# Context attention, product-key expert retrieval, then latent cross-attention with softmax

A Trainium2 kernel in raw Bass, and a series of changes to it. Each change is traced through the code, then its result is given.

The kernel runs three phases in turn: `attend_context` over B = 8 batches, `retrieve_experts` over blocks of R = 256 rows, and `attend_latents` over the batches again. In each phase every engine has its own program, with hardware `Fori` loops for the steady part and straight code at the ends. SP issues most of the DMAs, PE the matmuls and transposes into PSUM banks, Act the copies and table functions, DVE the statistics and selections, and Pool the masks, splits and reciprocal roots. Semaphores wrapped in `Signal` order the engines: `at(i, k)` gives the count for step k of turn i, and Pool adds each nonzero `start` once before the work. A `Chain` counts an engine's own dependent steps on a semaphore of its own.

## The inputs

The reference program's inputs, by name, type and shape:

~~~text
x: float32 [8, 512, 256]
ctx_1024: float32 [8, 64, 256]
L0_ffn_gamma: float32 [256]
L0_ffn_beta: float32 [256]
L0_ffn_w_q: float32 [2048, 256]
L0_ffn_keys: float32 [8, 64, 2, 128]
L0_ffn_key_in: float32 [4096, 256]
L0_ffn_key_out: float32 [4096, 256]
L1_xattn_ln_media_w: float32 [256]
L1_xattn_ln_media_b: float32 [256]
L1_xattn_ln_lat_w: float32 [256]
L1_xattn_ln_lat_b: float32 [256]
L1_xattn_Wq: float32 [256, 512]
L1_xattn_Wk: float32 [256, 512]
L1_xattn_Wv: float32 [256, 512]
L1_xattn_Wout: float32 [512, 256]
L1_ffn_weight: float32 [256, 256]
~~~

## The kernel

This version passes the check below. Parts that the changes do not touch are left out, as marked.

~~~python
import concourse.bass as bass
from concourse import mybir
from contextlib import ExitStack
F32 = mybir.dt.float32
F32R = mybir.dt.float32r
BF16 = mybir.dt.bfloat16
U32 = mybir.dt.uint32
ALU = mybir.AluOpType
ACT = mybir.ActivationFunctionType
AXX = mybir.AxisListType.X
P = 128
EPS = 1e-5
PICK_HALF = 32
class Signal:
    def __init__(self, sem, per, start=0):
        self.sem, self.per, self.start = sem, per, start
    def at(self, i, k):
        return i * self.per + (self.start + k)
class Chain:
    def __init__(self, eng, sem, base=0):
        self.eng, self.sem, self.base, self.n = eng, sem, base, 0
    def link(self, ins):
        ins.then_inc(self.sem, 1)
        self.n += 1
        return self.n
    def wait(self, k=None):
        self.eng.wait_ge(self.sem, self.base + (self.n if k is None else k))
    def wait_apart(self, passed):
        wait_apart(self.eng, self.sem, self.base + self.n, passed)
# ... lines 30 to 33 left out
def wait_apart(eng, sem, value, passed):
    eng.wait_ge(sem, value)
    eng.sem_inc(passed, 1)
def attend_context(nc, x, ctx, x1_dram, xt_dram, cst):
    B, N, D = x.shape
    S = ctx.shape[1]
    T, C = N // P, D // P
    PAIRS = D // 32
    SLICE = cst["key_rows"].shape[1] // B
    ident, neghalf, bn_out = cst["ident"], cst["neghalf"], cst["bn"]
    own = ExitStack()
    with own:
        def sb(name, shape, dt=F32):
            return own.enter_context(nc.sbuf_tensor(name, shape, dt))
        def two(name, shape, dt=F32):
            return [sb(f"{name}{p}", shape, dt) for p in range(2)]
        def sig(name, per=0, start=0):
            return Signal(own.enter_context(nc.semaphore(name)), per, start)
        bank = [own.enter_context(nc.psum_tensor(f"a_bank{i}", [P, 512], F32)) for i in range(8)]
# ... lines 53 to 89 left out
        def steps(eng, step):
            step(0, 0, True, True, False)
            with eng.Fori(0, (B - 4) // 2) as i:
                step(2 * i + 1, 1, True, True, True)
                step(2 * i + 2, 0, True, True, True)
            step(B - 3, 1, True, True, True)
            step(B - 2, 0, True, False, True)
            step(B - 1, 1, False, False, True)
        def at_batch(dram, b):
            return dram[bass.ds(b, 1), :, :].rearrange("a (t p) d -> p (a t) d", p=P)
        @block.sync
        def _(sp):
            def load_a(b):
                sp.wait_ge(rows_done.sem, rows_done.at(b, 0))
                sp.dma_start(xa[:, :, :], at_batch(x, b)).then_inc(xa_in.sem, 16)
            load_a(0)
            sp.dma_start(ctx_rows[:, :, :], ctx.rearrange("b s d -> (b s) d")
                         .rearrange("(t p) d -> p t d", p=P)).then_inc(ctx_in.sem, 16)
            for half in range(2):
                sp.dma_start(ctx_twice[64 * half:64 * half + 64, :, :],
                             ctx.rearrange("b s d -> s b d")).then_inc(ctx_in.sem, 16)
            load_a(1)
            for k, name in enumerate(("gamma", "beta")):
                sp.dma_start(gamma_beta[:, k, :], cst[name].rearrange("(c p) -> p c", p=P),
                             allow_slow_non_contiguous=True).then_inc(gb_in.sem, 16)
            def step(b, p, front, ahead, back):
                sp.wait_ge(x1_done.sem, x1_done.at(b, 0))
                sp.dma_start(xr[:, :, :], at_batch(x, b)).then_inc(xr_in.sem, 16)
                if ahead:
                    load_a(b + 2)
                for dst, src in ((cst["key_rows"], cst["key_in"]), (cst["key_up"], cst["key_out"])):
                    sp.dma_start(dst[:, bass.ds(b * SLICE, SLICE), :],
                                 src.rearrange("(u v) d -> u v d", u=P)[:, bass.ds(b * SLICE, SLICE), :]).then_inc(tables_in.sem, 16)
                if not back:
                    for dst, src in cst["key_loads"]:
                        sp.dma_start(dst, src).then_inc(tables_in.sem, 16)
                sp.wait_ge(x1_done.sem, x1_done.at(b, 2))
                sp.dma_start(at_batch(x1_dram, b), x1[:, :, :]).then_inc(x1_kept.sem, 16)
            steps(sp, step)
            sp.wait_ge(tables_in.sem, 16 * (2 * B + len(cst["key_loads"])))
            sp.wait_ge(x1_kept.sem, x1_kept.at(B, 0))
        @block.gpsimd
        def _(pool):
            setup = Chain(pool, consts.sem)
            setup.link(pool.memset(ident[:, :], 0.0))
            setup.link(pool.memset(mask_k[:, :], 1.0))
            setup.link(pool.memset(neghalf[:, :], -0.5))
            setup.link(pool.memset(mask_v[:, :, :, :], 0.0))
            setup.wait()
            setup.link(pool.affine_select(out=ident[:, :], in_=ident[:, :], compare_op=ALU.not_equal, fill=1.0,
                                          base=0, pattern=[[-1, P]], channel_multiplier=1))
            setup.link(pool.affine_select(out=mask_k[:, :], in_=mask_k[:, :], compare_op=ALU.is_ge, fill=0.0,
                                          base=0, pattern=[[-16, 8]], channel_multiplier=1))
            for half in range(2):
                setup.wait()
                setup.link(pool.memset(mask_v[64 * half:64 * half + 64, :, half, :], 1.0))
            setup.wait()
            setup.link(pool.affine_select(out=mask_k[:, :], in_=mask_k[:, :], compare_op=ALU.is_ge, fill=0.0,
                                          base=15, pattern=[[16, 8]], channel_multiplier=-1))
            setup.wait()
            for s in (rows_done, score_done, silu_done, value_done, attn_done, x1_done, bn_taken, x1_kept, xt_kept):
                pool.sem_inc(s.sem, s.start)
            def rsqrt(var, rs, b, which, chain):
                wait_apart(pool, var.sem, var.at(b, 1), passed.sem)
                chain.link(pool.tensor_scalar(var_eps[which][:, :], mean_var[which][:, :, 1], EPS, None, ALU.add))
                chain.wait()
                pool.tensor_tensor(rstd[which][:, :], var_eps[which][:, :], neghalf[:, 0:T], ALU.pow).then_inc(rs.sem, 1)
            def spread_keys(b, p, c, chain):
                if c == 0:
                    pool.wait_ge(score_done.sem, score_done.at(b, 0 - PAIRS))
                else:
                    chain.wait()
                chain.link(pool.tensor_tensor(keys_f[:, :, :],
                                              ctx_t[:, c, bass.ds(b * S, S)].unsqueeze(1).to_broadcast([P, 8, S]),
                                              mask_k[:, :].unsqueeze(2).to_broadcast([P, 8, S]), ALU.mult))
                chain.wait_apart(passed.sem)
                chain.link(pool.tensor_copy(keys_hi[p][:, c, :, :], keys_f[:, :, :]))
                chain.wait()
                last = pool.tensor_tensor(keys_lo[p][:, c, :, :], keys_f[:, :, :],
                                          keys_hi[p][:, c, :, :].bitcast(F32), ALU.subtract)
                if c < C - 1:
                    chain.link(last)
                else:
                    last.then_inc(keys_ready.sem, 1)
                    pool.wait_ge(keys_ready.sem, keys_ready.at(b, 1))
            def spread_values(b, p):
                pool.wait_ge(value_done.sem, value_done.at(b, 0 - C))
                pool.tensor_tensor(vals[p][:, :], ctx_twice[:, bass.ds(b, 1), :].rearrange("p a d -> p (a d)"),
                                   mask_v[:, :, :, :].rearrange("p a b c -> p (a b c)"), ALU.mult).then_inc(vals_ready.sem, 1)
            def spread_ahead(b, p, chain):
                spread_keys(b, p, 0, chain)
                rsqrt(var_x, rs_x, b, 0, chain)
                for c in range(1, C):
                    spread_keys(b, p, c, chain)
            first = Chain(pool, pool_own.sem)
            rsqrt(var_x, rs_x, 0, 0, first)
            pool.wait_ge(ctx_in.sem, 48)
            pool.wait_ge(ctx_ev.sem, C)
            for c in range(C):
                spread_keys(0, 0, c, first)
            spread_values(0, 0)
            spread_ahead(1, 1, first)
            spread_values(1, 1)
            AHEAD = 6
            assert first.n == 2 * AHEAD, first.n
            def step(b, p, front, ahead, back):
                ahead_before = AHEAD * (b if not isinstance(b, int) else min(b, B - 2))
                chain = Chain(pool, pool_own.sem, ahead_before + b + 2 * AHEAD)
                if ahead:
                    spread_ahead(b + 2, p, chain)
                rsqrt(var_1, rs_1, b, 1, chain)
                if ahead:
                    spread_values(b + 2, p)
                assert chain.n == (AHEAD + 1 if ahead else 1), chain.n
            steps(pool, step)
            pool.wait_ge(bn_var.sem, 1)
            pool.tensor_scalar(bn_ve[:, :], bn_mv[:, :, 1], EPS, None, ALU.add).then_inc(bn_rs_ready.sem, 1)
            pool.wait_ge(bn_rs_ready.sem, 1)
            pool.tensor_tensor(bn_rs[:, :], bn_ve[:, :], neghalf[:, 0:C], ALU.pow).then_inc(bn_rs_ready.sem, 1)
        @block.tensor
        def _(pe):
            pe.wait_ge(consts.sem, 9)
            pe.wait_ge(ctx_in.sem, 48)
            for c in range(C):
                for t in range(B * S // P):
                    last = pe.transpose(trans[c][:, t * P:(t + 1) * P], ctx_rows[:, t, c * P:(c + 1) * P], ident[:, :])
                last.then_inc(ctx_tr.sem, 1)
            pe.wait_ge(ctx_ev.sem, C)
            def front(b, p):
                pe.wait_ge(rows_done.sem, rows_done.at(b, 1))
# ... lines 220 to 227 left out
                for g in range(PAIRS):
# ... lines 229 to 232 left out
                    three_pass(pe, score[g % 2][:, :], w_hi, w_lo, q_hi[:, c, :], q_lo[:, c, :],
                               True, True).then_inc(score_done.sem, 1)
            def values(b, p):
                pe.wait_ge(silu_done.sem, silu_done.at(b, PAIRS))
# ... lines 237 to 259 left out
            def step(b, p, has_front, ahead, has_back):
                if has_front:
                    front(b + 1, 1 - p)
                if has_back:
                    back(b - 1)
                values(b, p)
# ... lines 266 to 269 left out
        def _(act):
            for c in range(C):
                act.wait_ge(ctx_tr.sem, c + 1)
                act.activation(ctx_t[:, c, :], trans[c][:, :], ACT.Copy).then_inc(ctx_ev.sem, 1)
            def front(b, p):
                for c in range(C):
                    act.wait_ge(front_tr.sem, front_tr.at(b, c + 1))
                    act.activation(q_hi[:, c, :], trans[c][:, :], ACT.Copy).then_inc(q_hi_done.sem, 1)
                for g in range(PAIRS):
                    act.wait_ge(score_done.sem, score_done.at(b, g + 1))
                    act.activation(acts[p][:, g, :], score[g % 2][:, :], ACT.Silu).then_inc(silu_done.sem, 1)
            def back(b):
                act.wait_ge(xt_kept.sem, xt_kept.at(b, 0))
                for c in range(C):
                    act.wait_ge(last_tr.sem, last_tr.at(b, c + 1))
                    act.activation(xt[:, c, :], trans[c][:, :], ACT.Copy).then_inc(xt_done.sem, 1)
                act.wait_ge(xt_done.sem, xt_done.at(b, C))
                act.dma_start(xt_dram[:, :, bass.ds(b * N, N)].rearrange("c p n -> p c n"), xt[:, :, :]).then_inc(xt_kept.sem, 16)
            def step(b, p, has_front, ahead, has_back):
                if has_front:
                    front(b + 1, 1 - p)
                if has_back:
                    back(b - 1)
                for c in range(C):
                    act.wait_ge(value_done.sem, value_done.at(b, c + 1))
                    act.activation(attn_t[:, c, :], value[c][:, :], ACT.Copy).then_inc(attn_done.sem, 1)
            front(0, 0)
            steps(act, step)
            back(B - 1)
            act.wait_ge(xt_kept.sem, xt_kept.at(B, 0))
        @block.vector
        def _(dve):
# ... lines 302 to 314 left out
            def front_moments(b, chain):
                dve.wait_ge(xa_in.sem, xa_in.at(b, 16))
                moments(chain, xa, 0).then_inc(var_x.sem, 1)
            def front_rows(b):
                dve.wait_ge(rs_x.sem, rs_x.at(b, 1))
                dve.wait_ge(var_x.sem, var_x.at(b, 1))
                normalise(rows, xa, 0).then_inc(rows_done.sem, 1)
            def queries_low(b):
# ... lines 323 to 331 left out
            def step(b, p, has_front, ahead, has_back):
# ... lines 333 to 352 left out
                normalise(rows1, x1, 1).then_inc(rows1_done.sem, 1)
            first = Chain(dve, dve_own.sem)
            front_moments(0, first)
            front_rows(0)
            queries_low(0)
            front_moments(1, first)
            front_rows(1)
            queries_low(1)
# ... lines 361 to 367 left out
            dve.wait_ge(gb_in.sem, 32)
            dve.tensor_tensor(bn_out[:, 0, :], bn_rs[:, :], gamma_beta[:, 0, :], ALU.mult).then_inc(bn_done.sem, 1)
            dve.wait_ge(bn_done.sem, 1)
            dve.tensor_tensor(bn_tmp[:, :], bn_mv[:, :, 0], bn_out[:, 0, :], ALU.mult).then_inc(bn_done.sem, 1)
            dve.wait_ge(bn_done.sem, 2)
            dve.tensor_tensor(bn_out[:, 1, :], gamma_beta[:, 1, :], bn_tmp[:, :], ALU.subtract).then_inc(bn_done.sem, 1)
            dve.wait_ge(bn_done.sem, 3)
def retrieve_experts(nc, xt_dram, x1_dram, w_q, keys, x2_dram, cst):
    H, K, _, KD = keys.shape
    E, D = cst["key_in"].shape
    N = x1_dram.shape[0]
    C, NV, R, T = D // P, E // P, 2 * P, 2
    BLOCKS = N // R
    TOP = 8
    PICKS = H * TOP
    HALF = PICK_HALF
    ident, bn = cst["ident"], cst["bn"]
    own = ExitStack()
    with own:
        def sb(name, shape, dt=F32):
            return own.enter_context(nc.sbuf_tensor(name, shape, dt))
        def sig(name, per=0, start=0):
            return Signal(own.enter_context(nc.semaphore(name)), per, start)
        bank = [own.enter_context(nc.psum_tensor(f"b_bank{i}", [P, 512], F32)) for i in range(8)]
        down_b, up_b, sim_b, tr_b = bank[0:2], bank[4], bank[5:7], bank[7]
        w_b = bank[2:4] + down_b
        key_hi = sb("b_key_hi", [P, C, NV, P], F32R)
        key_lo = sb("b_key_lo", [P, C, NV, P], F32R)
        key_up, gated = cst["key_up"], cst["key_rows"]
        score_w = sb("b_score_w", [P, C, 2 * H * K])
        hot_u = cst["hot_u"]
        hot_v = [sb(f"b_hot_v{h}", [P, NV, HALF], BF16) for h in range(2)]
        weigh_v = [cst["weigh_v0"], sb("b_weigh_v1", [P, 3, 2, NV, HALF], BF16)]
        ramp = sb("b_ramp", [P, P, 4], BF16)
        ramp8 = sb("b_ramp8", [P, TOP])
# ... lines 403 to 439 left out
        DVE_FIRST, DVE_TURN = 17, 30
        POOL_TILE = 7
# ... lines 442 to 447 left out
        def _(sp):
            def load_x(j):
                sp.wait_ge(xl_ready.sem, xl_ready.at(j, 0))
                sp.wait_ge(xn_ready.sem, xn_ready.at(j, 0))
                sp.dma_start(x_raw[:, :, :], xt_view[:, :, bass.ds(j * R, R)]).then_inc(raw_in.sem, 16)
            def rows_through(j, ahead):
                sp.wait_ge(kept.sem, kept.at(j, 0))
                sp.dma_start(x_rows[:, :, :], x1_dram[bass.ds(j * R, R), :].rearrange("(t p) d -> p t d", p=P)) \
                    .then_inc(rows_in.sem, 16)
                for t in range(T):
                    sp.wait_ge(x2_done.sem, x2_done.at(j, t + 1))
                    sp.dma_start(x2_dram[bass.ds(j * R + t * P, P), :], x_rows[:, t, :]).then_inc(kept.sem, 16)
                    if ahead and t == 0:
                        load_x(j + 2)
            load_x(0)
            load_x(1)
            with sp.Fori(0, BLOCKS - 2) as i:
                rows_through(i, True)
            rows_through(BLOCKS - 2, False)
            rows_through(BLOCKS - 1, False)
            sp.wait_ge(kept.sem, kept.at(BLOCKS, 0))
        @block.gpsimd
        def _(pool):
            pool.iota(ramp[:, :, :], [[1, P], [0, 4]], channel_multiplier=0,
                      allow_small_or_imprecise_dtypes=True).then_inc(consts.sem, 1)
            pool.iota(ramp8[:, :], [[1, TOP]], channel_multiplier=0,
                      allow_small_or_imprecise_dtypes=True).then_inc(consts.sem, 1)
            pool.wait_ge(consts.sem, 2)
            for s in (xn_ready, xl_ready, sims_done, topk_read, map_done, w_done, h_done, gelu_done, x2_done, kept):
                pool.sem_inc(s.sem, s.start)
            pool.memset(weigh_v[1][:, :, :, :, :], 0.0).then_inc(zeroed.sem, 1)
            pool.wait_ge(s_dve.sem, 1)
            pool.memset(weigh_v[0][:, :, :, :, :], 0.0).then_inc(zeroed.sem, 1)
            def place_picks(j, t, chain):
                wait_apart(pool, topk_done.sem, topk_done.at(j, t + 1), passed.sem)
                chain.link(pool.tensor_copy(coords_f[:, :, :], coords[:, :, :]))
                chain.link(pool.tensor_copy(at_f[:, :, :, :], best_at[:, :, :, :]))
                for a in range(2):
                    chain.wait()
                    hits = hit[:, a, :, :, :].rearrange("p h k i -> p (h k) i")
                    chain.link(pool.tensor_tensor(hits, coords_f[:, a, :].unsqueeze(2).to_broadcast([P, PICKS, TOP]),
                                                  ramp8[:, :].unsqueeze(1).to_broadcast([P, PICKS, TOP]), ALU.subtract))
                    chain.wait_apart(passed.sem)
                    chain.link(pool.tensor_scalar(hits, hits, 0.0, None, ALU.is_equal))
                    chain.wait()
                    last = pool.tensor_tensor(hit[:, a, :, :, :], hit[:, a, :, :, :],
                                              at_f[:, a, :, :].unsqueeze(2).to_broadcast([P, H, TOP, TOP]), ALU.mult)
                    if a == 0:
                        chain.link(last)
                last.then_inc(map_done.sem, 1)
            def split_low(j):
                pool.wait_ge(xh_ready.sem, xh_ready.at(j, 1))
                pool.tensor_tensor(x_lo[:, :, :], x_raw[:, :, :], x_hi[:, :, :].bitcast(F32), ALU.subtract) \
                    .then_inc(xl_ready.sem, 1)
            def prepare(j):
                chain = Chain(pool, pool_own.sem, j * (2 * POOL_TILE))
                place_picks(j, 0, chain)
                if not isinstance(j, int):
                    split_low(j)
                place_picks(j, 1, chain)
                assert chain.n == 2 * POOL_TILE, chain.n
            split_low(0)
            prepare(0)
            with pool.Fori(0, BLOCKS - 1) as i:
                prepare(i + 1)
        @block.tensor
        def _(pe):
            for a in range(2):
                for t in range(4):
                    last = pe.transpose(bank[a][:, t * P:(t + 1) * P], keys_rows[:, t, a * KD:(a + 1) * KD], ident[:, :])
                last.then_inc(s_tr.sem, 1)
            pe.wait_ge(s_act.sem, 2)
            for a in range(2):
                for c in range(C):
                    for h in range(H):
                        last = pe.matmul(bank[2 + 2 * a + c][:, h * K:(h + 1) * K], wq_all[a][:, h, c * P:(c + 1) * P],
                                         keys_t[:, a, h * K:(h + 1) * K], start=True, stop=True)
                    last.then_inc(s_tr.sem, 1)
            n = 0
            for c in range(C):
                for v in range(0, NV, 4):
                    b = (6 + n % 4) % 8
                    if n >= 4:
                        pe.wait_ge(s_act.sem, 6 + n - 3)
                        pe.wait_ge(s_dve.sem, 1 + n - 3)
                    for k in range(4):
                        last = pe.transpose(bank[b][:, k * P:(k + 1) * P], setup_rows[:, v + k, c * P:(c + 1) * P], ident[:, :])
                    last.then_inc(s_tr.sem, 1)
                    n += 1
            pe.wait_ge(s_act.sem, 6 + n)
            pe.wait_ge(s_dve.sem, 1 + n)
            def scores(j, t):
                if t == 0:
                    pe.wait_ge(xn_ready.sem, xn_ready.at(j, 1))
                pe.wait_ge(topk_read.sem, topk_read.at(j, t + 1 - 1))
                for a in range(2):
                    for c in range(C):
                        last = pe.matmul(sim_b[a][:, :], x_norm[:, c, t * P:(t + 1) * P],
                                         score_w[:, c, a * H * K:(a + 1) * H * K], start=(c == 0), stop=(c == C - 1))
                last.then_inc(sims_done.sem, 1)
            def down(j, groups=range(NV // 2)):
                pe.wait_ge(xl_ready.sem, xl_ready.at(j, 1))
                for g in groups:
                    pe.wait_ge(gelu_done.sem, gelu_done.at(j, g + 1 - 2))
                    for v in (2 * g, 2 * g + 1):
                        o = down_b[g % 2][:, (v % 2) * R:(v % 2 + 1) * R]
                        for c in range(C):
                            last = three_pass(pe, o, key_hi[:, c, v, :], key_lo[:, c, v, :], x_hi[:, c, :], x_lo[:, c, :],
                                              c == 0, c == C - 1)
                    last.then_inc(down_done.sem, 1)
            def turn_picks(j, t):
                pe.wait_ge(cat_ready.sem, cat_ready.at(j, t + 1))
                for k in range(3):
                    last = pe.transpose(tr_b[:, k * P:(k + 1) * P], cat[:, k, :, :].rearrange("p a b -> p (a b)"), ident[:, :])
                last.then_inc(tr_done.sem, 1)
            def weights(j, t):
                for q in range(8):
                    h = q // 4
                    if q % 4 == 0:
                        pe.wait_ge(gen_ready.sem, gen_ready.at(j, 2 * t + h + 1))
                    if t == 0 and q == 2:
                        pe.wait_ge(gelu_done.sem, gelu_done.at(j, NV // 2))
                    pe.wait_ge(h_done.sem, h_done.at(j, 8 * t + q + 1 - 4))
                    for mm in range(8):
                        m = (q % 4) * 8 + mm
                        for k in range(3):
                            last = pe.matmul(w_b[q % 4][:, mm * 64:(mm + 1) * 64], hot_u[h][:, :, m],
                                             weigh_v[h][:, k, :, :, m].rearrange("p r v -> p (r v)"),
                                             start=(k == 0), stop=(k == 2))
                    last.then_inc(w_done.sem, 1)
            def up(j, t):
                pe.wait_ge(h_done.sem, h_done.at(j, 8 * t + 8))
                pe.wait_ge(x2_done.sem, x2_done.at(j, t + 1 - 1))
                for v in range(NV):
                    last = pe.matmul(up_b[:, 0:D], gated[:, v, t * P:(t + 1) * P], key_up[:, v, :],
                                     start=(v == 0), stop=(v == NV - 1))
                last.then_inc(up_done.sem, 1)
            scores(0, 0)
            scores(0, 1)
            def turn(i, more):
                if isinstance(i, int) and i == 0:
                    down(0, range(0, NV // 4))
                    turn_picks(0, 0)
                    down(0, range(NV // 4, NV // 2))
                    scores(1, 0)
                else:
                    if more:
                        scores(i + 1, 0)
                    down(i)
                turn_picks(i, 1)
                weights(i, 0)
                up(i, 0)
                if more:
                    scores(i + 1, 1)
                weights(i, 1)
                up(i, 1)
                if more:
                    turn_picks(i + 1, 0)
            turn(0, True)
            with pe.Fori(0, BLOCKS - 2) as i:
                turn(i + 1, True)
            turn(BLOCKS - 1, False)
        @block.scalar
        def _(act):
            for a in range(2):
                act.wait_ge(s_tr.sem, a + 1)
                act.activation(keys_t[:, a, :], bank[a][:, :], ACT.Copy).then_inc(s_act.sem, 1)
            for a in range(2):
                for c in range(C):
                    act.wait_ge(s_tr.sem, 2 + 2 * a + c + 1)
                    act.activation(score_w[:, c, a * H * K:(a + 1) * H * K], bank[2 + 2 * a + c][:, :], ACT.Copy) \
                        .then_inc(s_act.sem, 1)
            n = 0
            for c in range(C):
                for v in range(0, NV, 4):
                    act.wait_ge(s_tr.sem, 6 + n + 1)
                    act.activation(key_hi[:, c, v:v + 4, :].rearrange("p a b -> p (a b)"), bank[(6 + n % 4) % 8][:, :], ACT.Copy) \
# ... lines 625 to 633 left out
            def split_high(j):
                act.activation(x_hi[:, :, :], x_raw[:, :, :], ACT.Copy).then_inc(xh_ready.sem, 1)
            def exps(j, t):
                act.wait_ge(topk_done.sem, topk_done.at(j, t + 1))
                act.activation(expo[:, :, :], delta[:, :, :], ACT.Exp).then_inc(exp_done.sem, 1)
            def gelus(j):
                for g in range(NV // 2):
                    act.wait_ge(down_done.sem, down_done.at(j, g + 1))
                    act.activation(gated[:, 2 * g:2 * g + 2, :].rearrange("p v n -> p (v n)"), down_b[g % 2][:, :], ACT.Gelu) \
                        .then_inc(gelu_done.sem, 1)
# ... lines 644 to 660 left out
        def _(dve):
# ... lines 662 to 758 left out
            def gate(j, t):
                dve.wait_ge(gelu_done.sem, gelu_done.at(j, NV // 2))
                for q in range(8):
                    dve.wait_ge(w_done.sem, w_done.at(j, 8 * t + q + 1))
# ... lines 763 to 765 left out
            def add_rows(j, t):
# ... lines 767 to 769 left out
                dve.tensor_tensor(x_rows[:, t, :], x_rows[:, t, :], up_b[:, 0:D], ALU.add).then_inc(x2_done.sem, 1)
            def turn(i, more, chain):
                one_hots(i, 0, chain)
                settle(i, 1, chain)
                if more:
                    choose(i + 1, 0, chain)
                take_picks(i, 1, chain)
                gate(i, 0)
                chain.wait()
                one_hots(i, 1, chain)
                if more:
                    settle(i + 1, 0, chain)
                add_rows(i, 0)
                gate(i, 1)
                if more:
                    choose(i + 1, 1, chain)
                add_rows(i, 1)
                if more:
                    take_picks(i + 1, 0, chain)
                    chain.wait()
# ... lines 790 to 793 left out
            take_picks(0, 0, first)
            first.wait()
            assert first.n == DVE_FIRST, first.n
            with dve.Fori(0, BLOCKS - 1) as i:
# ... lines 798 to 801 left out
def attend_latents(nc, ctx, x2_dram, wts, out_dram, cst):
    B, S, D = ctx.shape
    N = x2_dram.shape[0] // B
    INNER = wts["wq"].shape[1]
    H, C, T, CH = 8, D // P, N // P, INNER // P
    DH = INNER // H
    F = N + S
    SCALE = DH ** -0.5
    ident, neghalf = cst["ident"], cst["neghalf"]
    own = ExitStack()
    with own:
        def sb(name, shape, dt=F32):
            return own.enter_context(nc.sbuf_tensor(name, shape, dt))
        def sig(name, per=0, start=0):
            return Signal(own.enter_context(nc.semaphore(name)), per, start)
        score_b = [own.enter_context(nc.psum_tensor(f"c_score{i}", [P, 1024], F32)) for i in range(2)]
        turn_b = [own.enter_context(nc.psum_tensor(f"c_turn{i}", [P, 512], F32)) for i in range(2)]
        sum_b = [own.enter_context(nc.psum_tensor(f"c_sum{i}", [P, 512], F32)) for i in range(2)]
# ... lines 820 to 874 left out
        SETUP_DVE, SETUP_ACT = 12 + CH, 7 + CH + B
# ... lines 876 to 881 left out
        MEDIA_W, MEDIA_B, LAT_W, LAT_B = range(4)
        slots = [(), (0, 1), (2,), (3, 4)]
        SCALAR_CHUNKS = (1, 2, 3)
        pair_turns = {2 * c + 3: c for c in range(CH - 1)}
        def ev_wait(eng, j, n):
            turn, n = (-1, n + 5 * H) if n < 0 else (0, n)
            hh, fc = n // 5, n % 5
            if fc in SCALAR_CHUNKS:
                eng.wait_ge(ev_act.sem, ev_act.at(j, 3 * hh + fc + 24 * turn))
            else:
                eng.wait_ge(ev_dve.sem, ev_dve.at(j, 2 * hh + fc // 4 + 1 + 16 * turn))
        @block.sync
        def _(sp):
            sp.dma_start(ctx_rows, ctx.rearrange("b s d -> (b s) d").rearrange("(t p) d -> p t d", p=P)).then_inc(ld_ctx.sem, 16)
            for k, name in enumerate(("media_w", "media_b", "lat_w", "lat_b")):
                sp.dma_start(affine[:, k, :], wts[name].rearrange("(c p) -> p c", p=P),
                             allow_slow_non_contiguous=True).then_inc(ld_misc.sem, 16)
            sp.dma_start(lin_rows, wts["lin"].rearrange("(t p) d -> p t d", p=P)).then_inc(ld_misc.sem, 16)
            sp.dma_start(w_out[:, :, :], wts["wout"].rearrange("(c p) d -> p c d", p=P)).then_inc(ld_misc.sem, 16)
            for n in names:
                sp.dma_start(w_raw[n], wts[n].rearrange("(c p) n -> p c n", p=P)).then_inc(ld_w[n].sem, 16)
            def load_z(j):
                sp.wait_ge(z0_done.sem, z0_done.at(j, 0))
                sp.dma_start(xz[:, :, :], x2_dram[bass.ds(j * N, N), :].rearrange("(t p) d -> p t d", p=P)).then_inc(xz_in.sem, 16)
            def rows_through(j):
                sp.wait_ge(x3_done.sem, x3_done.at(j, 0))
                sp.dma_start(xr[:, :, :], x2_dram[bass.ds(j * N, N), :].rearrange("(t p) d -> p t d", p=P)).then_inc(xr_in.sem, 16)
            def store(j):
                sp.wait_ge(y_done.sem, y_done.at(j, 2))
                sp.dma_start(out_dram[bass.ds(j * N, N), :].rearrange("(t p) d -> p t d", p=P), x3[:, :, :]).then_inc(kept.sem, 16)
            load_z(0)
            sp.wait_ge(s_dve.sem, SETUP_DVE)
            with sp.Fori(0, B - 1) as i:
                rows_through(i)
                load_z(i + 1)
                store(i)
            rows_through(B - 1)
            store(B - 1)
            sp.wait_ge(kept.sem, kept.at(B, 0))
        @block.gpsimd
        def _(pool):
            chain = Chain(pool, s_pool.sem)
            chain.link(pool.memset(ones[:, :], 1.0))
            for e in range(2):
                for q in (q_hi[e], q_lo[e]):
                    chain.wait()
                    chain.link(pool.memset(q[64 * (1 - e):64 * (1 - e) + 64, :, :].bitcast(U32), 0))
            for s in (z0_done, exp_done, turned, ev_act, ev_dve, av_done, heads_done, x3_done, f_lo, y_done, kept):
                pool.sem_inc(s.sem, s.start)
            def rsqrt(chain, var, rs, j, k, which):
                wait_apart(pool, var.sem, var.at(j, k), passed.sem)
                chain.link(pool.tensor_scalar(var_eps[:, which, :], mean_var[:, which, :, 1], EPS, None, ALU.add))
                chain.wait()
                pool.tensor_tensor(rstd[:, which, :], var_eps[:, which, :], neghalf[:, 0:T], ALU.pow).then_inc(rs.sem, 1)
            pool.wait_ge(s_dve.sem, 2)
            chain.link(pool.tensor_scalar(var_eps[:, 0, :], mean_var[:, 0, :, 1], EPS, None, ALU.add))
            chain.wait()
            chain.link(pool.tensor_tensor(rstd[:, 0, :], var_eps[:, 0, :], neghalf[:, 0:T], ALU.pow))
            def values_of_context(j):
                wait_apart(pool, av_done.sem, av_done.at(j, 0), passed.sem)
                pool.tensor_copy(v_ctx[:, :], ctx_v[:, bass.ds(j, 1), :].rearrange("p a n -> p (a n)")).then_inc(vctx_done.sem, 1)
            def turn(j, more, chain):
                if more:
                    rsqrt(chain, var_z, rs_z, j + 1, 1, 0)
                    rsqrt(chain, var_z, rs_z, j + 1, 2, 1)
                if more:
                    values_of_context(j + 1)
                rsqrt(chain, var_x, rs_x, j, 1, 2)
            pool.wait_ge(s_act.sem, SETUP_ACT)
            first = Chain(pool, pool_own.sem)
            rsqrt(first, var_z, rs_z, 0, 1, 0)
            rsqrt(first, var_z, rs_z, 0, 2, 1)
            values_of_context(0)
            with pool.Fori(0, B - 1) as i:
                turn(i, True, Chain(pool, pool_own.sem, i * 3 + 2))
            turn(B - 1, False, Chain(pool, pool_own.sem, (B - 1) * 3 + 2))
        @block.tensor
        def _(pe):
            n = [0]
            def setup_step(last):
                last.then_inc(s_pe.sem, 1)
                n[0] += 1
# ... lines 964 to 992 left out
            def turn_rows(j, c):
# ... lines 994 to 1000 left out
                last.then_inc(proj_done.sem, 1)
            def project(j, first, last_one):
                if first == 2:
                    pe.wait_ge(exp_done.sem, exp_done.at(j, 0))
                    pe.wait_ge(zlo_done.sem, zlo_done.at(j, 1))
                for u in range(first, last_one + 1):
# ... lines 1007 to 1021 left out
                    last.then_inc(proj_done.sem, 1)
            def scores(j, hh, t):
                k = T * hh + t
                if k >= 2:
                    pe.wait_ge(exp_done.sem, exp_done.at(j, k + 1 - 2))
                c, e = hh // 2, hh % 2
                cols = slice(t * P, (t + 1) * P)
                for o, hi, lo in ((score_b[k % 2][:, 0:N], k_hi[:, c, :], k_lo[:, c, :]),
                                  (score_b[k % 2][:, N:F], ctx_k_hi[:, c, bass.ds(j * S, S)], ctx_k_lo[:, c, bass.ds(j * S, S)])):
                    last = three_pass(pe, o, q_hi[e][:, c, cols], q_lo[e][:, c, cols], hi, lo, True, True)
                last.then_inc(score_done.sem, 1)
# ... lines 1033 to 1045 left out
            def weigh_values(j, c):
# ... lines 1047 to 1059 left out
                last.then_inc(av_done.sem, 1)
            def attend(j, more):
                pe.wait_ge(proj_act.sem, proj_act.at(j, 14))
                pe.wait_ge(proj_dve.sem, proj_dve.at(j, 8))
# ... lines 1064 to 1076 left out
                weigh_values(j, CH - 1)
            def out_product(j, more):
                pe.wait_ge(heads_done.sem, heads_done.at(j, CH))
                if more:
# ... lines 1081 to 1121 left out
        def _(act):
# ... lines 1123 to 1142 left out
            def take_rows(j, c):
# ... lines 1144 to 1147 left out
                else:
                    act.wait_ge(proj_act.sem, proj_act.at(j, C))
                    act.activation(z_hi[:, :, :], zt[:, :, :], ACT.Copy).then_inc(zhi_done.sem, 1)
            def project(j, first, last_one):
                for u in range(first, last_one + 1):
                    act.wait_ge(proj_done.sem, proj_done.at(j, u + 1))
# ... lines 1154 to 1162 left out
            def take_chunk(j, hh, fc):
# ... lines 1164 to 1167 left out
                act.activation(probs_t[hh % 2][:, fc, :], turn_b[n % 2][:, :], ACT.Copy).then_inc(ev_act.sem, 1)
            def attend(j, more):
                def take_heads(c):
                    act.wait_ge(av_done.sem, av_done.at(j, c + 1))
# ... lines 1172 to 1208 left out
        def _(dve):
# ... lines 1210 to 1248 left out
            def prepare(j, chain, step):
                if step == 0:
                    dve.wait_ge(xz_in.sem, xz_in.at(j, 16))
                    moments(chain, xz, 0).then_inc(var_z.sem, 1)
                elif step == 1:
                    dve.wait_ge(rs_z.sem, rs_z.at(j, 1))
                    dve.wait_ge(var_z.sem, var_z.at(j, 1))
                    normalise(z0, xz, 0).then_inc(z0_done.sem, 1)
                    dve.wait_ge(z0_done.sem, z0_done.at(j, 1))
                    moments(chain, z0, 1).then_inc(var_z.sem, 1)
                else:
                    dve.wait_ge(rs_z.sem, rs_z.at(j, 2))
                    dve.wait_ge(var_z.sem, var_z.at(j, 2))
                    normalise(z1, z0, 1).then_inc(z1_done.sem, 1)
            def split_low(j):
                dve.wait_ge(zhi_done.sem, zhi_done.at(j, 1))
                dve.tensor_tensor(z_lo[:, :, :], zt[:, :, :], z_hi[:, :, :].bitcast(F32), ALU.subtract).then_inc(zlo_done.sem, 1)
            def project(j, first, last_one):
                for u in range(first, last_one + 1):
                    dve.wait_ge(proj_act.sem, proj_act.at(j, u + 1))
# ... lines 1269 to 1283 left out
            def take_chunk(j, hh, fc):
# ... lines 1285 to 1289 left out
                dve.tensor_copy(probs_t[hh % 2][0:w, fc, :], turn_b[n % 2][0:w, :]).then_inc(ev_dve.sem, 1)
            def attend(j, more, chain):
                for hh in range(H + 1):
                    for t in range(T):
# ... lines 1294 to 1296 left out
                        if hh < H:
                            dve.wait_ge(score_done.sem, score_done.at(j, k + 1))
                            dve.tensor_reduce(out=nmax[:, k:k + 1], in_=score_b[k % 2][:, 0:F], op=ALU.max, axis=AXX,
                                              negate=True).then_inc(max_done.sem, 1)
                        if t > 0 and hh < H:
                            invert(j, k - 1)
# ... lines 1303 to 1308 left out
                if more:
                    split_low(j + 1)
            def add_attention(j, chain, more):
                dve.wait_ge(xr_in.sem, xr_in.at(j, 16))
                dve.wait_ge(kept.sem, kept.at(j, 0))
# ... lines 1314 to 1317 left out
                dve.wait_ge(x3_done.sem, x3_done.at(j, 2))
                moments(chain, x3, 2).then_inc(var_x.sem, 1)
                if more:
                    project(j + 1, 6, 7)
                dve.wait_ge(rs_x.sem, rs_x.at(j, 1))
                dve.wait_ge(var_x.sem, var_x.at(j, 1))
                normalise(z0, x3, 2).then_inc(r3_done.sem, 1)
            def split_rows(j):
# ... lines 1326 to 1352 left out
def build(nc, x, ctx, gamma, beta, w_q, keys, key_in, key_out, media_w, media_b, lat_w, lat_b, wq, wk, wv, wout, lin, out):
    B, N, D = x.shape
    with ExitStack() as whole:
        ident = whole.enter_context(nc.sbuf_tensor("ident", [P, P], F32))
        neghalf = whole.enter_context(nc.sbuf_tensor("neghalf", [P, 8], F32))
        bn = whole.enter_context(nc.sbuf_tensor("bn", [P, 2, D // P], F32))
        cst = {"ident": ident, "neghalf": neghalf, "bn": bn, "gamma": gamma, "beta": beta}
        x1 = nc.dram_tensor("x1_rows", (B, N, D), F32).ap()
        xt = nc.dram_tensor("x1_norm_t", (D // P, P, B * N), F32).ap()
        x2 = nc.dram_tensor("x2_rows", (B * N, D), F32).ap()
        with ExitStack() as tables:
            rows = (P, key_in.shape[0] // P, D)
            cst["key_rows"] = tables.enter_context(nc.sbuf_tensor("key_rows", rows, F32))
            cst["key_up"] = tables.enter_context(nc.sbuf_tensor("key_up", rows, F32))
            cst["key_in"], cst["key_out"] = key_in, key_out
            hot_u = [tables.enter_context(nc.sbuf_tensor(f"b_hot_u{h}", [P, P, PICK_HALF], BF16)) for h in range(2)]
            weigh_v = tables.enter_context(nc.sbuf_tensor("b_weigh_v0", [P, 3, 2, rows[1], PICK_HALF], BF16))
# ... lines 1370 to 1383 left out
_INS = ["x", "ctx_1024", "L0_ffn_gamma", "L0_ffn_beta", "L0_ffn_w_q", "L0_ffn_keys", "L0_ffn_key_in", "L0_ffn_key_out",
        "L1_xattn_ln_media_w", "L1_xattn_ln_media_b", "L1_xattn_ln_lat_w", "L1_xattn_ln_lat_b",
        "L1_xattn_Wq", "L1_xattn_Wk", "L1_xattn_Wv", "L1_xattn_Wout", "L1_ffn_weight"]
_OUTS = [((8, 512, 256), "float32")]
def kernel(**inputs):
# ... lines 1389 to 1394 left out
    for name in _INS:
        a = _np.ascontiguousarray(inputs[name])
        arrays[f"in_{name}_dram"] = a
        args.append(nc.dram_tensor(f"in_{name}_dram", a.shape, _mybir.dt.from_np(a.dtype), kind="ExternalInput").ap())
    for i, (shape, dtype) in enumerate(_OUTS):
        dt = _mybir.dt.from_np(_np.dtype(dtype))
        args.append(nc.dram_tensor(f"out_{i}_dram", shape, dt, kind="ExternalOutput").ap())
# ... lines 1402 to 1406 left out
~~~

## The check

Each version is built for the chip and then run in the instruction-level simulator with its race detector on. The run must end, and the outputs must be finite and agree with the reference within bounds. A version can fail by a data race (a PSUM bank conflict among them), a semaphore race, a deadlock, NaN or inf, wrong values, a read of memory that it has not written, or a refusal by the build. The simulator fills memory that was never written with NaN and refuses most reads of bytes that still belong to an earlier tile.

## Change 1, to the kernel above

~~~diff
--- before.py
+++ after.py
@@ -126,7 +126,7 @@
                 sp.wait_ge(x1_done.sem, x1_done.at(b, 2))
                 sp.dma_start(at_batch(x1_dram, b), x1[:, :, :]).then_inc(x1_kept.sem, 16)
             steps(sp, step)
-            sp.wait_ge(tables_in.sem, 16 * (2 * B + len(cst["key_loads"])))
+            sp.wait_ge(tables_in.sem, 32)
             sp.wait_ge(x1_kept.sem, x1_kept.at(B, 0))
         @block.gpsimd
         def _(pool):
@@ -149,6 +149,8 @@
             setup.wait()
             for s in (rows_done, score_done, silu_done, value_done, attn_done, x1_done, bn_taken, x1_kept, xt_kept):
                 pool.sem_inc(s.sem, s.start)
+            pool.wait_ge(ctx_in.sem, 48)
+            pool.wait_ge(ctx_ev.sem, C)
             def rsqrt(var, rs, b, which, chain):
                 wait_apart(pool, var.sem, var.at(b, 1), passed.sem)
                 chain.link(pool.tensor_scalar(var_eps[which][:, :], mean_var[which][:, :, 1], EPS, None, ALU.add))
~~~

The change lowers the sync engine's closing wait on `tables_in` in `attend_context` to 32, and adds Pool waits on `ctx_in` and `ctx_ev` before the startup work. Two things are to be checked: whether every load into `key_rows`, `key_up` and the `key_loads` destinations has landed before `retrieve_experts` reads them, and whether `ctx_ev` reaches `C` without anything Pool issues after the new waits.

Each SP `step` issues two slice loads, and step 0, with `back` False, adds the `key_loads`. With B = 8 that is 16 slice loads and more, so a wait for 32 does not cover them. SP also issues every step's `x1_dram` store after that step's loads, and still closes on `x1_kept.at(B, 0)`, the count after the eighth store. Both sides of that store are 128 rows in their slowest dimension, so it uses all 16 DMA engines. The Trainium skill (DMA: Bandwidth & Descriptors) states that an engine consumes a ring in order and that its semaphore increment lands after every earlier write of that engine. The last store's full count therefore covers every table load.

`ctx_in` gets 48 from three SP loads behind `load_a(0)`, whose `rows_done.at(0, 0)` the `sem_inc` loop meets before the new waits. PE needs `consts` at 9, which the nine executed `setup.link` calls give, then transposes. Act opens with the copies that raise `ctx_ev` to C = 2. That path is complete without Pool's later work.

Verdict: it passes the check.

Result: the version passed the check.

## Change 2, to the kernel above

This one passes the check and is taken as given; a later change starts from it.

~~~diff
--- before.py
+++ after.py
@@ -502,11 +502,9 @@
             def prepare(j):
                 chain = Chain(pool, pool_own.sem, j * (2 * POOL_TILE))
                 place_picks(j, 0, chain)
-                if not isinstance(j, int):
-                    split_low(j)
+                split_low(j)
                 place_picks(j, 1, chain)
                 assert chain.n == 2 * POOL_TILE, chain.n
-            split_low(0)
             prepare(0)
             with pool.Fori(0, BLOCKS - 1) as i:
                 prepare(i + 1)
@@ -545,9 +543,9 @@
                         last = pe.matmul(sim_b[a][:, :], x_norm[:, c, t * P:(t + 1) * P],
                                          score_w[:, c, a * H * K:(a + 1) * H * K], start=(c == 0), stop=(c == C - 1))
                 last.then_inc(sims_done.sem, 1)
-            def down(j, groups=range(NV // 2)):
+            def down(j):
                 pe.wait_ge(xl_ready.sem, xl_ready.at(j, 1))
-                for g in groups:
+                for g in range(NV // 2):
                     pe.wait_ge(gelu_done.sem, gelu_done.at(j, g + 1 - 2))
                     for v in (2 * g, 2 * g + 1):
                         o = down_b[g % 2][:, (v % 2) * R:(v % 2 + 1) * R]
@@ -586,9 +584,8 @@
             scores(0, 1)
             def turn(i, more):
                 if isinstance(i, int) and i == 0:
-                    down(0, range(0, NV // 4))
+                    down(0)
                     turn_picks(0, 0)
-                    down(0, range(NV // 4, NV // 2))
                     scores(1, 0)
                 else:
                     if more:
~~~

## Change 3, on top of change 2

~~~diff
--- before.py
+++ after.py
@@ -149,6 +149,8 @@
             setup.wait()
             for s in (rows_done, score_done, silu_done, value_done, attn_done, x1_done, bn_taken, x1_kept, xt_kept):
                 pool.sem_inc(s.sem, s.start)
+            pool.wait_ge(ctx_in.sem, 48)
+            pool.wait_ge(ctx_ev.sem, C)
             def rsqrt(var, rs, b, which, chain):
                 wait_apart(pool, var.sem, var.at(b, 1), passed.sem)
                 chain.link(pool.tensor_scalar(var_eps[which][:, :], mean_var[which][:, :, 1], EPS, None, ALU.add))
@@ -182,14 +184,9 @@
                 for c in range(1, C):
                     spread_keys(b, p, c, chain)
             first = Chain(pool, pool_own.sem)
-            rsqrt(var_x, rs_x, 0, 0, first)
-            pool.wait_ge(ctx_in.sem, 48)
-            pool.wait_ge(ctx_ev.sem, C)
-            for c in range(C):
-                spread_keys(0, 0, c, first)
-            spread_values(0, 0)
-            spread_ahead(1, 1, first)
-            spread_values(1, 1)
+            for b in range(2):
+                spread_ahead(b, b, first)
+                spread_values(b, b)
             AHEAD = 6
             assert first.n == 2 * AHEAD, first.n
             def step(b, p, front, ahead, back):
~~~

The change adds Pool waits on `ctx_in` and `ctx_ev` ahead of the startup work, and replaces the written-out first two batches with a loop over `spread_ahead` and `spread_values`. Two things are to be checked: whether `ctx_ev` reaches `C` without needing `rs_x` of batch 0, and whether the `pool_own` counts stay right with `rsqrt` for batch 0 placed between its `spread_keys` calls.

PE's program opens with `pe.wait_ge(consts.sem, 9)` and `pe.wait_ge(ctx_in.sem, 48)`. Pool's setup performs nine links on `consts`, all before the new waits. The 48 comes from three SP loads behind `load_a(0)`, which waits for `rows_done.at(0, 0)`, given by Pool's `sem_inc` loop, also earlier. PE then transposes into `trans[c]`, and Act's first loop copies each into `ctx_t` and raises `ctx_ev`, C = 2 times. `rs_x` stands nowhere on that path, and both waits precede every Pool read of `ctx_t` and `ctx_twice`.

With C = 2, `spread_keys` links three times for c = 0 and twice for c = 1, where `last` raises `keys_ready` instead. `rsqrt` links once. One `spread_ahead` gives 3 + 1 + 2 = 6, and two give 12 = `2 * AHEAD`. Inside `rsqrt`, `chain.wait()` needs count 4, so the c = 0 subtraction has read `keys_f` before c = 1 rewrites it. The root's own input, `var_x.at(0, 1)`, comes from `front_moments(0)`, whose printed wait is for the load of `load_a(0)`.

Verdict: it passes the check.

Result: the version passed the check.

## Change 4, to the kernel above

~~~diff
--- before.py
+++ after.py
@@ -182,14 +182,9 @@
                 for c in range(1, C):
                     spread_keys(b, p, c, chain)
             first = Chain(pool, pool_own.sem)
-            rsqrt(var_x, rs_x, 0, 0, first)
-            pool.wait_ge(ctx_in.sem, 48)
-            pool.wait_ge(ctx_ev.sem, C)
-            for c in range(C):
-                spread_keys(0, 0, c, first)
-            spread_values(0, 0)
-            spread_ahead(1, 1, first)
-            spread_values(1, 1)
+            for b in range(2):
+                spread_ahead(b, b, first)
+                spread_values(b, b)
             AHEAD = 6
             assert first.n == 2 * AHEAD, first.n
             def step(b, p, front, ahead, back):
@@ -380,7 +375,7 @@
     BLOCKS = N // R
     TOP = 8
     PICKS = H * TOP
-    HALF = PICK_HALF
+    HALF = 32
     ident, bn = cst["ident"], cst["bn"]
     own = ExitStack()
     with own:
~~~

The change replaces Pool's written-out startup, including its waits on `ctx_in` and `ctx_ev`, with a loop over `spread_ahead` and `spread_values`, and writes `HALF` as 32. Two things are to be checked: whether the `pool_own` counts hold with batch 0's `rsqrt` after its first `spread_keys`, and whether Pool's reads of `ctx_t` and `ctx_twice` are ordered after the writes that fill them.

With C = 2, `spread_keys` links three times for c = 0 and twice for c = 1, and `rsqrt` links once between them. Each `spread_ahead` therefore adds 6, and two add 12 = `2 * AHEAD`, so the assertion and the later chain bases hold. `HALF` keeps its value, since `PICK_HALF` is 32.

Act writes `ctx_t` from `trans[c]` after PE's transposes. Those need `ctx_in` at 48, from SP loads queued behind `load_a(0)`, which itself waits for `rows_done.at(0, 0)` from Pool's `sem_inc` loop. After that loop Pool goes straight to `spread_keys(0, 0, 0, first)`. Its one wait before the multiply is `score_done.at(0, 0 - PAIRS)`, a count PAIRS below the initial one, and it says nothing of `ctx_ev`. The multiply into `keys_f` then reads `ctx_t[:, c, bass.ds(b * S, S)]` with c = 0 while the context loads, eight transposes and Act's copy are still to come.

`spread_values(0, 0)` likewise reads `ctx_twice` without a wait on `ctx_in`, but it stands behind both key spreads. The unwritten `ctx_t` is read first.

Verdict: it reads memory that it has not written, or goes out of bounds.

Result: the version read memory that it had not written, or went out of bounds.

~~~text
RuntimeError: Attempt to read data for sbuf tensor a_ctx_t (id: 15) accessed memory that's uninitialized
~~~
